# A change to a kernel

A Trainium2 kernel in raw Bass. Each change is traced through the code before it is run; then its result is given, and at the end why.

## The reference

~~~python
import numpy as np
import jax
import jax.numpy as jnp
def _softmax(x, axis=-1):
    return jax.nn.softmax(x, axis=axis)
def _gelu(x):
    return jax.nn.gelu(x, approximate=True)
def _silu(x):
    return jax.nn.silu(x)
def _sigmoid(x):
    return jax.nn.sigmoid(x)
def _layernorm(x, axis=-1, eps=1e-05):
    m = jnp.mean(x, axis=axis, keepdims=True)
    v = jnp.var(x, axis=axis, keepdims=True)
    return (x - m) / jnp.sqrt(v + eps)
def _scatter_add(tgt, idx, src, axis=0):
    return tgt.at[idx].add(src)
def _segment_sum(src, seg, n):
    return jax.ops.segment_sum(src, seg, n)
kernel_name = 'mk_prb_d1_jaxref_r4_58ec1c'
def setup_inputs(seed: int=0):
    np.random.seed(seed)
    _w = jnp.asarray
    def _L0_attn_setup():
        import jax, jax.numpy as jnp
        import numpy as np
        NUM_HEADS = 16
        D_MODEL = 256
        HEAD_DIM = D_MODEL // NUM_HEADS
        EPS = 1e-06
        def _feature_map(x):
            return jax.nn.elu(x) + 1.0
        key = jax.random.key(seed)
        ks = jax.random.split(key, 9)
        B, S, D = (4, 2048, D_MODEL)
        scale = 1.0 / np.sqrt(D)
        inputs_q = jax.random.normal(ks[0], (B, S, D), dtype=jnp.float32)
        Wq = jax.random.normal(ks[1], (D, D), dtype=jnp.float32) * scale
        Wk = jax.random.normal(ks[2], (D, D), dtype=jnp.float32) * scale
        Wv = jax.random.normal(ks[3], (D, D), dtype=jnp.float32) * scale
        Wo = jax.random.normal(ks[4], (D, D), dtype=jnp.float32) * scale
        bq = jnp.zeros((D,), jnp.float32)
        bk = jnp.zeros((D,), jnp.float32)
        bv = jnp.zeros((D,), jnp.float32)
        bo = jnp.zeros((D,), jnp.float32)
        return {'inputs_q': inputs_q, 'Wq': Wq, 'bq': bq, 'Wk': Wk, 'bk': bk, 'Wv': Wv, 'bv': bv, 'Wo': Wo, 'bo': bo}
    _L0_attn_in = _L0_attn_setup()
    def _L0_ffn_setup():
        import jax, jax.numpy as jnp
        import numpy as np
        MODEL_DIM = 256
        HIDDEN = 512
        NUM_GROUPS = 2
        EXPERTS_PER_GP = 4
        NUM_EXPERTS = NUM_GROUPS * EXPERTS_PER_GP
        TOP_K = 2
        B, T = (2, 512)
        def _swiglu(x):
            a, b = jnp.split(x, 2, axis=-1)
            return jax.nn.silu(a) * b
        key = jax.random.key(seed)
        ks = jax.random.split(key, 7)
        s = 0.02
        return {'x': jax.random.normal(ks[0], (B, T, MODEL_DIM), jnp.float32), 'w_in': jax.random.normal(ks[1], (HIDDEN * 2, MODEL_DIM), jnp.float32) * s, 'w_out': jax.random.normal(ks[2], (MODEL_DIM, HIDDEN), jnp.float32) * s, 'w1': jax.random.normal(ks[3], (HIDDEN * 2, MODEL_DIM), jnp.float32) * s, 'w2': jax.random.normal(ks[4], (NUM_EXPERTS, MODEL_DIM, HIDDEN), jnp.float32) * s, 'wg': jax.random.normal(ks[5], (NUM_GROUPS, MODEL_DIM), jnp.float32) * s, 'we': jax.random.normal(ks[6], (NUM_EXPERTS, MODEL_DIM), jnp.float32) * s, 'gb': jnp.zeros((NUM_GROUPS,), jnp.float32), 'eb': jnp.zeros((NUM_EXPERTS,), jnp.float32)}
    _L0_ffn_in = _L0_ffn_setup()
    _d = {'L0_attn_inputs_q': _L0_attn_in['inputs_q'], 'L0_attn_Wq': _L0_attn_in['Wq'], 'L0_attn_bq': _L0_attn_in['bq'], 'L0_attn_Wk': _L0_attn_in['Wk'], 'L0_attn_bk': _L0_attn_in['bk'], 'L0_attn_Wv': _L0_attn_in['Wv'], 'L0_attn_bv': _L0_attn_in['bv'], 'L0_attn_Wo': _L0_attn_in['Wo'], 'L0_attn_bo': _L0_attn_in['bo'], 'L0_ffn_w_in': _L0_ffn_in['w_in'], 'L0_ffn_w_out': _L0_ffn_in['w_out'], 'L0_ffn_w1': _L0_ffn_in['w1'], 'L0_ffn_w2': _L0_ffn_in['w2'], 'L0_ffn_wg': _L0_ffn_in['wg'], 'L0_ffn_we': _L0_ffn_in['we'], 'L0_ffn_gb': _L0_ffn_in['gb'], 'L0_ffn_eb': _L0_ffn_in['eb']}
    _x0 = _d['L0_attn_inputs_q']
    _d['L0_attn_inputs_q'] = jax.random.normal(jax.random.fold_in(jax.random.key(seed), 1), (16, 512, 256), dtype=_x0.dtype)
    del _x0
    return _d
def reference(L0_attn_inputs_q, L0_attn_Wq, L0_attn_bq, L0_attn_Wk, L0_attn_bk, L0_attn_Wv, L0_attn_bv, L0_attn_Wo, L0_attn_bo, L0_ffn_w_in, L0_ffn_w_out, L0_ffn_w1, L0_ffn_w2, L0_ffn_wg, L0_ffn_we, L0_ffn_gb, L0_ffn_eb):
    def _L0_attn_ref(inputs_q, Wq, bq, Wk, bk, Wv, bv, Wo, bo):
        import jax, jax.numpy as jnp
        import numpy as np
        NUM_HEADS = 16
        D_MODEL = 256
        HEAD_DIM = D_MODEL // NUM_HEADS
        EPS = 1e-06
        def _feature_map(x):
            return jax.nn.elu(x) + 1.0
        B, S, D = inputs_q.shape
        H, Dh = (NUM_HEADS, HEAD_DIM)
        q = (inputs_q @ Wq + bq).reshape(B, S, H, Dh)
        k = (inputs_q @ Wk + bk).reshape(B, S, H, Dh)
        v = (inputs_q @ Wv + bv).reshape(B, S, H, Dh)
        q = _feature_map(q)
        k = _feature_map(k)
        kv = jnp.einsum('bkhd,bkhm->bhdm', k, v)
        out = jnp.einsum('bqhd,bhdm->bqhm', q, kv)
        normalizer = jnp.einsum('bqhd,bkhd->bqh', q, k)
        normalizer = jnp.maximum(normalizer, EPS)
        out = out / normalizer[..., None]
        out = out.reshape(B, S, D)
        return out @ Wo + bo
    def _L0_ffn_ref(x, w_in, w_out, w1, w2, wg, we, gb, eb):
        import jax, jax.numpy as jnp
        import numpy as np
        MODEL_DIM = 256
        HIDDEN = 512
        NUM_GROUPS = 2
        EXPERTS_PER_GP = 4
        NUM_EXPERTS = NUM_GROUPS * EXPERTS_PER_GP
        TOP_K = 2
        B, T = (2, 512)
        def _swiglu(x):
            a, b = jnp.split(x, 2, axis=-1)
            return jax.nn.silu(a) * b
        Bs, Ts, C = x.shape
        S = Bs * Ts
        flat = x.reshape(S, C)
        shared = _swiglu(flat @ w_in.T) @ w_out.T
        g_probs = jax.nn.softmax(flat @ wg.T + gb, axis=-1)
        g_idx = jnp.argmax(g_probs, axis=-1)
        e_logits = flat @ we.T + eb
        egid = jnp.arange(NUM_EXPERTS) // EXPERTS_PER_GP
        masked = jnp.where(g_idx[:, None] == egid[None, :], e_logits, -jnp.inf)
        e_probs = jax.nn.softmax(masked, axis=-1)
        g_prob = jnp.take_along_axis(g_probs, g_idx[:, None], axis=1)
        p_expert = e_probs * g_prob
        topv, topi = jax.lax.top_k(p_expert, TOP_K)
        w_se = jnp.zeros((S, NUM_EXPERTS), x.dtype).at[jnp.arange(S)[:, None], topi].add(topv)
        h = _swiglu(flat @ w1.T)
        routed = jnp.zeros_like(shared)
        for e in range(NUM_EXPERTS):
            routed = routed + h * w_se[:, e:e + 1] @ w2[e].T
        return (shared + routed).reshape(Bs, Ts, C)
    x = L0_attn_inputs_q
    xn = _layernorm(x, axis=-1)
    x = x + _L0_attn_ref(xn, L0_attn_Wq, L0_attn_bq, L0_attn_Wk, L0_attn_bk, L0_attn_Wv, L0_attn_bv, L0_attn_Wo, L0_attn_bo) + _L0_ffn_ref(xn, L0_ffn_w_in, L0_ffn_w_out, L0_ffn_w1, L0_ffn_w2, L0_ffn_wg, L0_ffn_we, L0_ffn_gb, L0_ffn_eb)
    return x
_drawn_inputs = setup_inputs
def setup_inputs(seed=0):
    import zlib
    import numpy as np
    out = dict(_drawn_inputs(seed))
    spreads = {'L0_attn_bq': (0.0, 2.0),
     'L0_attn_bk': (0.0, 2.0),
     'L0_attn_bv': (0.0, 0.8),
     'L0_attn_bo': (0.0, 0.8),
     'L0_ffn_gb': (0.0, 0.8),
     'L0_ffn_eb': (0.0, 0.8)}
    factors = {'L0_attn_Wq': 55.32,
     'L0_attn_Wk': 28.52,
     'L0_ffn_w1': 8.0,
     'L0_ffn_w2': 8.0,
     'L0_ffn_wg': 8.0,
     'L0_ffn_we': 8.0,
     'L0_attn_Wv': 8.0,
     'L0_attn_Wo': 5.575,
     'L0_ffn_w_in': 8.0,
     'L0_ffn_w_out': 8.0}
    for name, (base, spread) in spreads.items():
        noise = np.random.default_rng([zlib.crc32(name.encode()), seed]).standard_normal(out[name].shape)
        drawn = base * np.exp(spread * noise) if base else spread * noise
        out[name] = jnp.asarray(drawn.astype(out[name].dtype))
    for name, factor in factors.items():
        out[name] = (out[name] * factor).astype(out[name].dtype)
    return out
~~~

## The kernel

This version passes the check below. Parts that the changes do not touch are left out, as marked.

~~~python
import numpy as np
import concourse.bass as bass
from concourse import mybir
from contextlib import ExitStack
def layer_program(nc, x, w_k, w_v, w_q, w_o, w_in, w_out, w_exp, w_rt, b_q, b_kl, b_o,
                  c_stay, c_round, out):
    f32, f32r, bf16, i32 = mybir.dt.float32, mybir.dt.float32r, mybir.dt.bfloat16, mybir.dt.int32
    ALU = mybir.AluOpType
    ACT = mybir.ActivationFunctionType
    AX = mybir.AxisListType.X
    P = 128
    HP = 32
    QG = P // HP
    B, S, D = 16, 512, 256
    N = B * S
    TB = S // P
    DC = D // P
    HC = 4
    E = 8
    NCLS = 12
    PAIRS = [(j, i) for j in range(4) for i in range(j + 1, 4)]
    NSLOT = 32
    TILES = (N + NCLS * (P - 1)) // P
    NH = (TILES + TB - 1) // TB
    NT = NH * TB
    GT = 2 * TB
    NG = (TILES + GT - 1) // GT
    LAST_TILES = TILES - (NG - 1) * GT
    CAP = N + P
    SENT = NCLS * CAP
    ROWS = SENT + P
    H1 = 512
    HR = H1 + 4
# ... lines 34 to 38 left out
    h_d = nc.dram_tensor("h_d", (ROWS, HR), f32, kind="Internal").ap()
    xn_d = nc.dram_tensor("xn_d", (S, D), f32, kind="Internal").ap()
    ctx = ExitStack()
    with ctx:
        def sb(name, shape, dt):
            return ctx.enter_context(nc.sbuf_tensor(name, shape, dt))
        def sem(name):
            return ctx.enter_context(nc.semaphore(name))
        def pair(name, shape):
            return sb(name + "_hi", shape, f32r), sb(name + "_lo", shape, f32r)
        KL = D + 10
# ... lines 50 to 62 left out
        wstage = sb("wstage", [P, 1024], f32)
# ... lines 64 to 66 left out
        xnT_hi, xnT_lo = pair("xnT", [P, DC, S])
# ... lines 68 to 73 left out
        h_hi, h_lo = pair("h", [P, HC, S])
# ... lines 75 to 89 left out
        triones = sb("triones", [P, 2, P], bf16)
# ... lines 91 to 123 left out
        oh = sb("oh", [P, TB, NSLOT], bf16)
        rank = sb("rank", [P, TB + 1, NSLOT], f32)
        run = sb("run", [P, NSLOT], f32)
        pos = sb("pos", [P, TB], f32)
        pos_i = sb("pos_i", [P, TB], i32)
        tok = sb("tok", [P, TB], f32)
        rows = hrow[:, :, H1:HR].bitcast(i32)
        cnt_i = sb("cnt_i", [P, NSLOT], i32)
        memb = sb("memb", [P, NSLOT], f32)
        memt = relut[:, 1, 256:256 + 3 * NSLOT].rearrange("p (n c) -> p n c", n=3)
        info = sb("info", [P, 4], f32)
        info_i = sb("info_i", [1, 3 * NT], i32)
# ... lines 136 to 142 stand in the diff
        hs = [hrow[:, t, 0:H1] for t in range(TB)]
        def phik(t):
            return hrow[:, t // 2, (t % 2) * D:(t % 2 + 1) * D]
        xn_blocks = xt[:, :, :].rearrange("p t d -> p (t d)").rearrange("p (b c k) -> p b c k", c=DC, k=32)
        xT = hrow[:, 0:DC, 0:S]
# ... lines 148 to 155 stand in the diff
        slot_ea = crow[:, 16 + NSLOT:16 + 2 * NSLOT]
        slot_eb = crow[:, 16 + 2 * NSLOT:16 + 3 * NSLOT]
        slot_rel = crow[:, 16 + 3 * NSLOT:16 + 4 * NSLOT]
        sums = relut[:, 1, 352:352 + 4 * NSLOT].rearrange("p (n c) -> p n c", n=2)
        part128 = cpart[:, 0:1]
# ... lines 161 to 164 left out
        bank = [ctx.enter_context(nc.psum_tensor(f"bank{i}", [P, 512], f32)) for i in range(8)]
# ... lines 166 to 186 left out
        wexp_split = sem("wexp_split")
# ... lines 188 to 194 left out
        rt_done = sem("rt_done")
# ... lines 196 to 221 left out
        oh_rdy = sem("oh_rdy")
# ... lines 223 to 226 left out
        rank_rd = sem("rank_rd")
# ... lines 228 to 237 left out
        infoi_rdy = sem("infoi_rdy")
        ends_rdy = sem("ends_rdy")
        zero_set = sem("zero_set")
        zero_st = sem("zero_st")
# ... lines 242 to 246 left out
        tab_ld = sem("tab_ld")
        h_ld = [sem(f"h_ld{t}") for t in range(TB)]
        out_st = [sem(f"out_st{t}") for t in range(GT)]
        idxc_rdy = sem("idxc_rdy")
        cur_rdy = sem("cur_rdy")
        tr_done = sem("tr_done")
        thi2 = sem("thi2")
        tlo2 = sem("tlo2")
# ... lines 255 to 261 left out
        def wait_apart(e, s, n):
            wait(e, s, n)
            if not isinstance(n, int):
                e.sem_inc(passed, 1)
        def rows_of(engine, first, n):
            return nc.values_load_multi_w_load_instructions(at_i[:, bass.ds(first, n)], [engine], min_val=0, max_val=SENT,
                                                            skip_runtime_bounds_check_because="tile_list sums one slot or none for each tile")[1]
        def first_row(b):
            return isinstance(b, int) and b == 0
# ... lines 271 to 299 left out
        def mm3(e, to, w_hi, w_lo, m_hi_, m_lo_, first_, last_, free=False):
            e.matmul(to, w_hi, m_hi_, start=first_, stop=False, skip_group_check=free)
            e.matmul(to, w_hi, m_lo_, start=False, stop=False, skip_group_check=free)
            return e.matmul(to, w_lo, m_hi_, start=False, stop=last_, skip_group_check=free)
        def pieces(e, at, t, first):
            for i in range(first, first + 2):
                e.dma_start(hb[t][32 * i:32 * i + 32, :].rearrange("p (b f) -> p b f", b=TB),
                            h_d[bass.ds(at, P), i * P:(i + 1) * P].rearrange("(b p) f -> p b f", b=TB)).then_inc(h_ld[t], 16)
        @block.sync
        def _(sp):
# ... lines 310 to 325 left out
            def next_rows(b):
# ... lines 327 to 329 left out
                for i in range(4):
                    sp.dma_start(xt[32 * i:32 * i + 32, :, :].rearrange("p t d -> p (t d)").rearrange("p (b f) -> p b f", f=D // 4),
                                 xn_d[:, i * (D // 4):(i + 1) * (D // 4)].rearrange("(b p) f -> p b f", p=32)).then_inc(xn_ld, 16)
            def load(b, last):
                def unit():
                    sp.dma_start(wstage[:, 0:UNIT], w_exp[:, bass.ds(b * UNIT + W1, UNIT)]).then_inc(w_ld, 16)
                if first_row(b):
                    sp.wait_ge(w1_split, 1)
                    loads(out_w_ld, [], stage_out)
                    sp.wait_ge(ffn_split, HC)
                    sp.dma_start(res[:, :, :], x_rows(0)).then_inc(r_ld, 16)
                    next_rows(0)
                    sp.wait_ge(ffn_split, HC + 1)
                    unit()
                else:
                    if not last:
# ... lines 346 to 348 left out
                    sp.dma_start(out_rows(b - 1), res[:, :, :]).then_inc(base_st, 16)
                    wait_apart(sp, base_st, 16 * b)
                    sp.dma_start(res[:, :, :], x_rows(b)).then_inc(r_ld, 16)
                    sp.wait_ge(wexp_split, b)
                    unit()
# ... lines 354 to 384 stand in the diff
                for t in (2, 3):
# ... lines 386 to 396 stand in the diff
                pe.wait_ge(stay_ld, 16)
                for t in range(TB):
                    pe.wait_ge(xn_rdy, t + 1)
                    for c in range(DC):
                        mm = pe.transpose(bank[2 + 2 * c][:, t * P:(t + 1) * P], phik(t)[:, c * P:(c + 1) * P], ident)
                        if t == TB - 1:
                            mm.then_inc(t_done, 1)
            def warm_up(n):
                pe.wait_ge(warm_set, 1)
                for _ in range(n):
                    pe.matmul(bank[7][:, 0:P], triones[:, 1, :], triones[:, 1, :], start=True, stop=True)
            w1_hi = wone_hi[:, :].rearrange("p (c n) -> p c n", c=DC)
            w1_lo = wone_lo[:, :].rearrange("p (c n) -> p c n", c=DC)
            def hidden(j, banks):
                for half in range(2):
                    lo = half * 512 + j * P
                    for c in range(DC):
                        mm = mm3(pe, bank[banks[half]][:, :], win_hi[:, c, lo:lo + P], win_lo[:, c, lo:lo + P],
                                 xnT_hi[:, c, :], xnT_lo[:, c, :], c == 0, c == DC - 1)
                mm.then_inc(hid_done, 1)
            def routed(t, banks):
                for half in range(2):
                    for c in range(DC):
# ... lines 420 to 425 stand in the diff
                        wait(pe, rg_rdy, TB * b)
                    x_hi, x_lo = xnT_hi[:, :, t * P:(t + 1) * P], xnT_lo[:, :, t * P:(t + 1) * P]
                    for c in range(DC):
                        if t == 0:
                            pe.wait_ge(tlo, DC * b + c + 1)
                        mm = mm3(pe, bank[t][:, 0:KL], x_hi[:, c, :], x_lo[:, c, :],
                                 wk_hi[:, c, 0:KL], wk_lo[:, c, 0:KL], c == 0, c == DC - 1)
                    mm.then_inc(k_done, 1)
                    if first_row(b) and t == 0:
# ... lines 435 to 437 left out
                    for c in range(DC):
                        mm = mm3(pe, bank[7 if t < 2 else 0][:, (t % 2) * D:(t % 2 + 1) * D], x_hi[:, c, :], x_lo[:, c, :],
                                 wv_hi[:, c, :], wv_lo[:, c, :], t % 2 == 0 and c == 0, c == DC - 1, True)
                    if t % 2 == 1:
                        mm.then_inc(v_done, 1)
                if first_row(b):
                    pe.wait_ge(w_split, 3)
                for o in range(DC):
                    if o == 1:
                        wait(pe, base_rdy, DC * b - 1)
                    for c in range(DC):
                        mm = mm3(pe, bank[4 + o][:, :], wq_hi[:, c, o * P:(o + 1) * P], wq_lo[:, c, o * P:(o + 1) * P],
                                 xnT_hi[:, c, :], xnT_lo[:, c, :], c == 0, c == DC - 1)
                    mm.then_inc(q_done, 1)
                if first_row(b):
# ... lines 453 to 459 left out
                for c in range(DC):
                    for t in range(TB):
                        for n in range(QG):
                            at = c * P + n * HP
                            mm = pe.matmul(bank[2][n * HP:(n + 1) * HP, c * (HP + 1):(c + 1) * (HP + 1)], phik(t)[:, at:at + HP],
                                           v[:, t, c, n, :], start=(c == 0 and t == 0), stop=(t == TB - 1), skip_group_check=True)
                mm.then_inc(acc_done, 1)
                if first_row(b):
                    pe.wait_ge(ffn_split, 2)
                hidden(1, (0, 1))
                if first_row(b):
                    pe.wait_ge(w1_split, 2)
                pe.wait_ge(eq_rdy, DC * (b + 1))
                routed(0, (3, 4))
                pe.wait_ge(oh_rdy, b + 1)
                W = NSLOT
                pe.matmul(bank[5][:, 256:256 + TB * W], triones[:, 0, :], oh[:, :, :].rearrange("p t c -> p (t c)"),
                          start=True, stop=False, skip_group_check=True)
                for n in range(TB, 0, -1):
                    o = 256 + (TB + 1 - n) * W
                    mm = pe.matmul(bank[5][:, o:o + n * W], triones[:, 1, :], oh[:, 0:n, :].rearrange("p t c -> p (t c)"),
                                   start=False, stop=(n == 1), skip_group_check=True)
                mm.then_inc(rt_done, 1)
                pe.wait_ge(phiq_rdy, DC * (b + 1))
                pe.wait_ge(kstep, KS * b + 2)
                pe.wait_ge(sil_rdy, HC * b + 1)
                for c in range(DC):
                    for t in range(TB):
                        mm = pe.matmul(bank[6][32 * t:32 * t + 32, 0:P], khead[:, c, :], phiq[:, c, t * P:(t + 1) * P],
                                       start=(c == 0), stop=(c == DC - 1))
                mm.then_inc(nb_done, 1)
                pe.wait_ge(kstep, KS * b + 3)
                pe.wait_ge(gate_rdy, HC * b + 1)
                routed(1, (7, 2))
                pe.wait_ge(gate_rdy, HC * b + 2)
# ... lines 495 to 497 left out
                if first_row(b):
# ... lines 499 to 501 left out
                for c in range(DC):
                    mm = pe.matmul(bank[4][:, c * D:(c + 1) * D], kvT[:, c, :], wo[:, c, :], start=True, stop=True)
                mm.then_inc(m_done, 1)
                pe.wait_ge(rn_rdy, b + 1)
                for c in range(DC):
                    mm = pe.matmul(bank[(6, 2)[c]][:, :], spread[:, c, :], qn_hi[:, 1, :], start=True, stop=True)
                    mm.then_inc(nb_done, 1)
# ... lines 509 to 512 left out
                if last:
                    pe.wait_ge(info_rdy, 1)
                    pe.wait_ge(mlo_rdy, B)
                    for n in range(3):
                        mm = pe.matmul(bank[4][0:1, n * NT:(n + 1) * NT], info[0:NT, n:n + 1], ident[0:NT, 0:NT],
                                       start=True, stop=True)
                    mm.then_inc(info_done, 1)
                pe.wait_ge(qn_rdy, DC * (b + 1))
                def y(t):
                    return bank[5 + t // 2][:, (t % 2) * D:(t % 2 + 1) * D]
                pe.wait_ge(rank_rd, b + 1)
                if first_row(b):
                    pe.wait_ge(ffn_split, HC + 1)
                for js in ((0, 1), (2,)):
                    pe.wait_ge(hlo_rdy, HC * b + js[-1] + 1)
                    for t in range(TB):
                        for j in js:
                            mm3(pe, y(t), h_hi[:, j, t * P:(t + 1) * P], h_lo[:, j, t * P:(t + 1) * P],
                                wout_hi[:, j, :], wout_lo[:, j, :], t % 2 == 0 and j == 0, False, True)
                pe.wait_ge(mlo_rdy, b + 1)
# ... lines 533 to 538 stand in the diff
                    mm = mm3(pe, y(t), h_hi[:, 3, t * P:(t + 1) * P], h_lo[:, 3, t * P:(t + 1) * P],
                             wout_hi[:, 3, :], wout_lo[:, 3, :], False, True, True)
                    if t % 2 == 1:
                        mm.then_inc(y_done, 1)
            warm_up(WARM)
            first_transposes()
            pe.wait_ge(w_split, 1)
            rounds(pe, batch, B)
            pe.wait_ge(wexp_split, B)
# ... lines 548 to 557 stand in the diff
                    at = [nc.snap(r, [mybir.EngineType.PE], min_val=0, max_val=(E - 1) * HC * D)
                          for r in expert_regs[2 * t:2 * t + 2]]
                    apart = last and t == tiles - 1
                    wait(pe, ysum, GT * g + t - (6 if apart else 7))
                    if first_row(g) and t in (5, 6):
                        pe.wait_ge(base_rdy, DC * B - 6 + t)
                    pe.wait_ge(tlo2, GT * g + t + 1)
# ... lines 565 to 579 stand in the diff
            def high_parts(stage):
                for buf, _, hi, _ in stage:
                    act.copy(hi, buf).then_inc(w_round, 1)
            def first_high():
                for c in range(DC):
                    act.wait_ge(t_done, c + 1)
                    act.copy(xnT_hi[:, c, :], bank[2 + 2 * c][:, :]).then_inc(thi, 1)
            def t_high(b):
                act.wait_ge(xT_rdy, 2 * b)
                act.wait_ge(hid_done, HC * b)
                act.wait_ge(rh_done, TB * b)
                for c in range(DC):
                    act.copy(xnT_hi[:, c, :], xT[:, c, :]).then_inc(thi, 1)
# ... lines 593 to 601 left out
            def silu(b, j, gate_bank):
                act.wait_ge(hid_done, HC * b + j + 1)
                wait(act, hlo_rdy, HC * b + j - 1)
                act.activation(gated[:, j % 2, :], bank[gate_bank][:, :], ACT.Silu).then_inc(sil_rdy, 1)
            def high(b, j):
                act.wait_ge(gate_rdy, HC * b + j + 1)
                act.copy(h_hi[:, j, :], gated[:, j % 2, :]).then_inc(hhi_rdy, 1)
            def routed_silu(b, t, gate_bank):
                act.wait_ge(rh_done, TB * b + t + 1)
                act.activation(hs[t], bank[gate_bank][:, :], ACT.Silu).then_inc(rsil_rdy, 1)
            def batch(b, last):
# ... lines 613 to 615 left out
                for i in range(2):
                    act.wait_ge(v_done, 2 * b + i + 1)
                    wait(act, acc_done, b)
                    act.copy(v[:, 2 * i:2 * i + 2, :, :, 0:HP].rearrange("p t c h n -> p (t c h) n"),
                             bank[7 if i == 0 else 0][:, :].rearrange("p (o n) -> p o n", n=HP)).then_inc(v_rdy, 1)
# ... lines 621 to 634 left out
                for o in range(DC):
                    act.wait_ge(q_done, DC * b + o + 1)
                    act.wait_ge(phik_rdy, 2 * b + o + 1)
                    act.activation(expt[:, o, :], bank[4 + o][:, :], ACT.Relu, bias=nbq[:, o:o + 1], scale=-1.0).then_inc(neg_rdy, 1)
# ... lines 639 to 659 left out
                act.copy(m_hi[:, :, :].rearrange("p c n -> p (c n)"), bank[4][:, :]).then_inc(mhi_rdy, 1)
                for c in range(DC):
                    act.wait_ge(qn_rdy, DC * b + c + 1)
                    act.copy(qn_hi[:, c, :], qn[:, c, :]).then_inc(qhi_rdy, 1)
# ... lines 664 to 667 left out
                if not last:
# ... lines 669 to 676 left out
            act.wait_ge(q_w_ld, 16)
            high_parts(stage_q)
            act.wait_ge(in_w_ld, 16 * 2)
            high_parts(stage_in)
            rounds(act, batch, B)
# ... lines 682 to 688 stand in the diff
                    rows_at = rows_of(mybir.EngineType.Activation, g * GT + TB, GT)
                for t in range(tiles):
                    if not first_row(g) or t > 1:
                        if first_row(g) and t == 2:
                            act.wait_ge(y_done, DC * B)
                        high_tile(t, g)
                    if not last:
                        pieces(act, rows_at[t], t % TB, 2)
            act.wait_ge(infoi_rdy, 1)
            act.wait_ge(zero_st, 16 * (NCLS + 1))
            act.wait_ge(hs_st, 16 * TB * B)
            act.wait_ge(xT_rdy, 2 * (B - 1))
            rows_at = rows_of(mybir.EngineType.Activation, 0, TB)
            pieces(act, rows_at[1], 1, 0)
            pieces(act, rows_at[1], 1, 2)
            act.wait_ge(qlo_rdy, DC * B)
            for t in range(2, TB):
                pieces(act, rows_at[t], t, 2)
            act.wait_ge(hid_done, HC * B)
            act.wait_ge(rh_done, TB * B)
# ... lines 709 to 712 left out
        def _(dve):
            LN_LINKS, RT_LINKS = 2, 21
            TOTAL = 1
# ... lines 716 to 743 left out
            def first_normalise():
                dve.wait_ge(rstd_rdy, 1)
                for t in range(TB):
                    dve.tensor_scalar(phik(t).rearrange("p (c i k) -> p c i k", c=DC, k=32),
                                      xt[:, t, :].rearrange("p (i c k) -> p c i k", c=DC, k=32),
                                      mv[:, t, 0:1], rstd[:, t:t + 1], ALU.subtract, ALU.mult).then_inc(xn_rdy, 1)
# ... lines 750 to 754 left out
            def first_low():
                for c in range(DC):
                    dve.wait_ge(thi, c + 1)
                    dve.tensor_tensor(xnT_lo[:, c, :], bank[2 + 2 * c][:, :], xnT_hi[:, c, :].bitcast(f32), ALU.subtract).then_inc(tlo, 1)
            def x_transposed(b, half):
# ... lines 760 to 762 left out
                dve.transpose(xT[:, :, half * 256:half * 256 + 256].rearrange("p c (b k) -> p b c k", k=32),
                              xn_blocks[:, 8 * half:8 * half + 8, :, :]).then_inc(xT_rdy, 1)
            def t_low(b):
                for c in range(DC):
                    dve.wait_ge(thi, DC * b + c + 1)
                    dve.tensor_tensor(xnT_lo[:, c, :], xT[:, c, :], xnT_hi[:, c, :].bitcast(f32), ALU.subtract).then_inc(tlo, 1)
            def base(b):
                dve.wait_ge(res_rdy, b + 1)
                for n in range(2):
                    dve.wait_ge(y_done, DC * b + n + 1)
                    two = res[:, 2 * n:2 * n + 2, :].rearrange("p t d -> p (t d)")
                    dve.tensor_tensor(two, two, bank[5 + n][:, :], ALU.add).then_inc(base_rdy, 1)
            def logits_in(b):
# ... lines 776 to 780 left out
                dve.tensor_tensor(l8, l8, lmax[:, :, 1:3].unsqueeze(3).broadcast_to([P, TB, 2, 4]), ALU.subtract).then_inc(lg_rdy, 1)
# ... lines 782 to 795 left out
            def best_two(b):
# ... lines 797 to 809 left out
                ins.then_inc(oh_rdy, 1)
            rank_bank = bank[5][:, 256:256 + 5 * NSLOT].rearrange("p (t c) -> p t c", c=NSLOT)
            def ranks_in(b):
                dve.wait_ge(rt_done, b + 1)
                dve.tensor_tensor(rank[:, :, :], rank_bank, run[:, :].unsqueeze(1).broadcast_to([P, TB + 1, NSLOT]),
                                  ALU.add).then_inc(rank_rd, 1)
            def table_rows(b):
                wait(dve, hs_st, 16 * TB * b)
                dve.wait_ge(rank_rd, b + 1)
# ... lines 819 to 831 left out
            def gate(b, j, up_bank):
                dve.wait_ge(sil_rdy, HC * b + j + 1)
                dve.tensor_tensor(gated[:, j % 2, :], gated[:, j % 2, :], bank[up_bank][:, :], ALU.mult).then_inc(gate_rdy, 1)
            def routed_gate(b, t, up_bank):
                dve.wait_ge(rsil_rdy, TB * b + t + 1)
                dve.tensor_tensor(hs[t], hs[t], bank[up_bank][:, :], ALU.mult).then_inc(rg_rdy, 1)
            def batch(b, last):
                start(LN_LINKS + PER * b)
                def k_in(t):
                    dve.wait_ge(k_done, TB * b + t + 1)
                    dve.tensor_tensor(kb[:, t, :], bank[t][:, 0:D], bk, ALU.add)
                    dve.tensor_tensor(lg[:, t, :], bank[t][:, D:KL], brt, ALU.add).then_inc(kb_rdy, 1)
                def phi_k(i):
# ... lines 845 to 847 left out
                    dve.scalar_tensor_tensor(hrow[:, i, 0:H1],
                                             kb[:, 2 * i:2 * i + 2, :].rearrange("p t n -> p (t n)"), 0.0,
                                             expt[:, i, :], ALU.max, ALU.add).then_inc(phik_rdy, 1)
                if not first_row(b):
                    if not last:
                        norm(b + 1)
                    base(b - 1)
                for t in range(TB):
                    k_in(t)
                    if first_row(b) and t == 2:
                        stats_in(1)
                    if first_row(b) and t == 3:
                        norm_out(1, True)
                    if t == 1 and not first_row(b) and not last:
# ... lines 862 to 866 left out
                wait(dve, rt_done, b)
                best_two(b)
                if first_row(b):
                    dve.wait_ge(ffn_split, HC)
                for o in range(DC):
                    dve.wait_ge(eq_rdy, DC * b + o + 1)
                    wait(dve, nb_done, 3 * (b - 1) + 1)
                    dve.tensor_tensor(phiq[:, o, :], expt[:, o, :], relut[:, o, :], ALU.add).then_inc(phiq_rdy, 1)
                acc = bank[2][:, 0:DC * (HP + 1)].rearrange("p (c n) -> p c n", c=DC)
                if first_row(b):
                    dve.wait_ge(out_w_ld, 16 * 3)
                dve.wait_ge(acc_done, b + 1)
                dve.tensor_copy(ksum[:, :], acc[:, :, HP]).then_inc(kstep, 1)
                dve.wait_ge(kstep, KS * b + 1)
                for c in range(DC):
                    ins = dve.tensor_scalar(khead[:, c, :], heads[:, c, :], ksum[:, c:c + 1], None, ALU.mult)
                ins.then_inc(kstep, 1)
                gate(b, 0, 7)
                for c in range(DC):
                    ins = dve.scalar_tensor_tensor(kvm[:, c, :], bv[:, c, :], ksum[:, c:c + 1], acc[:, c, 0:HP],
                                                   ALU.mult, ALU.add)
                ins.then_inc(kstep, 1)
                dve.wait_ge(kstep, KS * b + 3)
                dve.tensor_tensor(kvm[:, :, :], kvm[:, :, :], head.unsqueeze(1).broadcast_to([P, DC, HP]),
                                  ALU.mult).then_inc(kvm_rdy, 1)
                gate(b, 1, 1)
                ranks_in(b)
                if last:
                    dve.wait_ge(wexp_split, B)
                    dve.wait_ge(rank_rd, B)
                    dve.tensor_copy(ends, rank[0:1, TB, :]).then_inc(ends_rdy, 1)
                table_rows(b)
                dve.wait_ge(kvm_rdy, b + 1)
                wait(dve, m_done, b)
                for i in range(4):
                    rows = slice(HP * i, HP * i + HP)
                    ins = dve.transpose(kvT[rows, :, HP * i:HP * i + HP], kvm[rows, :, :])
                ins.then_inc(kvT_rdy, 1)
                routed_gate(b, 1, 2)
                dve.wait_ge(nb_done, 3 * b + 1)
                dve.tensor_scalar(rn, bank[6][:, 0:P], EPS_N, None, ALU.max).then_inc(kstep, 1)
# ... lines 908 to 917 left out
                if last:
                    tiles_of_slots()
                routed_gate(b, 3, 7)
                if last:
                    tile_list()
                for c in range(DC):
                    dve.wait_ge(nb_done, 3 * b + 2 + c)
                    dve.tensor_tensor(qn[:, c, :], phiq[:, c, :], bank[(6, 2)[c]][:, :], ALU.mult).then_inc(qn_rdy, 1)
                dve.wait_ge(mhi_rdy, b + 1)
                mflat = "p c n -> p (c n)"
                dve.tensor_tensor(m_lo[:, :, :].rearrange(mflat), bank[4][:, :], m_hi[:, :, :].rearrange(mflat).bitcast(f32),
                                  ALU.subtract).then_inc(mlo_rdy, 1)
                gate(b, 2, 1)
                if last:
                    dve.wait_ge(info_done, 1)
                    dve.tensor_copy(experts_i.rearrange("p t n -> p n t"), bank[4][0:1, 0:2 * NT].rearrange("p (n t) -> p n t", n=2))
                    dve.tensor_copy(at_i, bank[4][0:1, 2 * NT:3 * NT]).then_inc(infoi_rdy, 1)
                for c in range(DC):
                    dve.wait_ge(qhi_rdy, DC * b + c + 1)
                    dve.tensor_tensor(qn_lo[:, c, :], qn[:, c, :], qn_hi[:, c, :].bitcast(f32), ALU.subtract).then_inc(qlo_rdy, 1)
# ... lines 938 to 953 left out
            def tiles_of_slots():
                dve.wait_ge(v_link, LN_LINKS + PER * (B - 1) + RT_LINKS)
# ... lines 956 to 960 left out
                while k < NSLOT:
                    step(dve.tensor_tensor(sums[:, 1 - a, NSLOT:], sums[:, a, NSLOT:],
                                           sums[:, a, NSLOT - k:2 * NSLOT - k], ALU.add))
                    a, k = 1 - a, 2 * k
                assert a == TOTAL
            def tile_list():
                first, end = sums[:, TOTAL, NSLOT - 1:2 * NSLOT - 1], sums[:, TOTAL, NSLOT:]
                step(dve.tensor_scalar(memb[:, :], first, part, None, ALU.is_le))
                step(dve.scalar_tensor_tensor(memb[:, :], end, part, memb[:, :], ALU.is_gt, ALU.mult))
# ... lines 970 to 974 left out
                dve.tensor_scalar(info[:, 2:3], info[:, 2:3], float(SENT), None, ALU.add).then_inc(info_rdy, 1)
            def low_parts(stage, n):
                for buf, _, hi, lo in stage:
                    n += 1
                    dve.wait_ge(w_round, n)
                    ins = dve.tensor_tensor(lo, buf, hi.bitcast(f32), ALU.subtract)
                ins.then_inc(w_split, 1)
            def transposed(t, g):
                dve.wait_ge(h_ld[t % TB], 64 * (2 * g + t // TB + 1))
                wait(dve, tlo2, GT * g + t - 1)
                dve.transpose(hT[t % 2].rearrange("p j (b k) -> p b j k", b=TB),
# ... lines 986 to 992 stand in the diff
            start(0)
            norm(0)
            first_normalise()
            low_parts(stage_kv[0:2], 0)
# ... lines 997 to 1003 left out
            dve.tensor_copy(triones[:, 0, :], tri_f)
# ... lines 1005 to 1009 left out
            rounds(dve, batch, B)
            def add(t, g, n, to):
                wts = cur[:, t // TB, t % TB, :].bitcast(f32)
                if n == 0:
                    dve.tensor_scalar(ring[t], bank[to][:, 0:D], wts[:, 1:2], None, ALU.mult).then_inc(ystep, 1)
                else:
                    dve.scalar_tensor_tensor(ring[t], bank[to][:, D:2 * D], wts[:, 2:3], ring[t],
                                             ALU.mult, ALU.add).then_inc(ysum, 1)
            def ahead(step, t, g, last):
# ... lines 1019 to 1023 left out
            def group(g, last):
                tiles = LAST_TILES if last else GT
                for t in range(tiles):
# ... lines 1027 to 1030 left out
                    else:
                        dve.wait_ge(sw_done, GT * g + t + 1)
                    add(t, g, 0, t)
                    ahead(low, t + 3, g, last)
                    dve.wait_ge(ystep, GT * g + t + 1)
                    if last and t == tiles - 1:
                        dve.wait_ge(sw_done, GT * g + t + 1)
# ... lines 1038 to 1041 left out
            dve.wait_ge(base_st, 16 * B)
            dve.wait_ge(m_done, B)
            rounds(dve, group, NG)
        @block.gpsimd
        def _(pool):
            pool.memset(mhalf[:, :], -0.5).then_inc(pool_set, 1)
            pool.memset(rows[:, :, 3:4], 0).then_inc(pool_set, 1)
# ... lines 1049 to 1052 left out
            def low(j, n, hhi, hlo):
                pool.wait_ge(hhi, n + 1)
                for half in range(2):
                    cols = slice(half * 256, half * 256 + 256)
                    ins = pool.tensor_tensor(h_lo[:, j, cols], gated[:, j % 2, cols], h_hi[:, j, cols].bitcast(f32), ALU.subtract)
                ins.then_inc(hlo, 1)
            def split(n, to, cols):
                wait_apart(pool, w_ld, 16 * (n + 1))
                half = cols // 2
                for k in range(2):
                    ins = pool.tensor_copy(wexp_hi[:, bass.ds(to + k * half, half)], wstage[:, k * half:(k + 1) * half])
                ins.then_inc(g_link, 1)
                pool.wait_ge(g_link, n + 1)
                for k in range(2):
                    ins = pool.tensor_tensor(wexp_lo[:, bass.ds(to + k * half, half)], wstage[:, k * half:(k + 1) * half],
                                             wexp_hi[:, bass.ds(to + k * half, half)].bitcast(f32), ALU.subtract)
                ins.then_inc(wexp_split, 1)
            def batch(b, last):
                def scatter(d, src, t, done):
                    pool.indirect_dma_start(d, bass.IndirectOffsetOnAxis(ap=pos_i[:, t:t + 1], axis=0), src, None).then_inc(done, 16)
# ... lines 1073 to 1076 left out
                    ins.then_inc(res_rdy, 1)
                if not first_row(b):
                    if not last:
                        reciprocal_root(b + 1)
                    biased()
# ... lines 1082 to 1090 stand in the diff
                    wait_apart(pool, rg_rdy, TB * b + t + 1)
                    scatter(h_d, hrow[:, t, 0:HR], t, hs_st)
                wait_apart(pool, row_rdy, b + 1)
                for t in range(TB):
                    h_out(t)
                low(2, HC * b + 2, hhi_rdy, hlo_rdy)
                low(3, HC * b + 3, hhi_rdy, hlo_rdy)
                if first_row(b):
# ... lines 1099 to 1103 left out
            def low_part(buf, hi, lo, done):
                for b_, h_, l_ in zip(cut_in(buf, 4), cut_in(hi, 4), cut_in(lo, 4)):
                    ins = pool.tensor_tensor(l_, b_, h_.bitcast(f32), ALU.subtract)
# ... lines 1107 to 1109 left out
            def in_low(j):
                for buf, _, hi, lo in stage_in:
                    for at in (j * P, 512 + j * P):
                        ins = pool.tensor_tensor(lo[:, at:at + P], buf[:, at:at + P], hi[:, at:at + P].bitcast(f32), ALU.subtract)
# ... lines 1114 to 1126 left out
            def entries(g, half):
                wait_apart(pool, tab_ld, 16 * TB * (2 * g + half + 1))
                for t in range(TB):
                    wait_apart(pool, out_st[TB * half + t], 16 * g)
                pool.tensor_copy(cur[:, half, :, :], tab[:, bass.ds((2 * g + half) * TB, TB), :]).then_inc(cur_rdy, 1)
                wait_apart(pool, cur_rdy, 2 * g + half + 1)
                pool.tensor_copy(idx_cur[:, half, :], cur[:, half, :, 0]).then_inc(idxc_rdy, 1)
            def scatter(g, t):
                if t % TB == 0:
                    wait_apart(pool, idxc_rdy, 2 * g + t // TB + 1)
                wait_apart(pool, ysum, GT * g + t + 1)
                pool.indirect_dma_start(out, bass.IndirectOffsetOnAxis(ap=idx_cur[:, t // TB, t % TB:t % TB + 1], axis=0), ring[t], None,
                                        bounds_check=N - 1, oob_is_err=False, compute_op=ALU.add).then_inc(out_st[t], 16)
# ... lines 1140 to 1147 left out
            pool.wait_ge(base_st, 16 * B)
# ... lines 1149 to 1151 left out
def constants(bv):
    P, D, N = 128, 256, 8192
# ... lines 1154 to 1211 left out
~~~

## The check

Each version is built for the chip and then run in the instruction-level simulator with its race detector on. The run must end, and the outputs must be finite and agree with the reference within bounds. A version can fail by a data race, a semaphore race, a deadlock, NaN or inf, wrong values, a read of memory that it has not written, or a refusal by the build. The simulator fills memory that was never written with NaN and refuses most reads of bytes that still belong to an earlier tile.

## Change 1, to the kernel above

~~~diff
--- before.py
+++ after.py
@@ -136,7 +136,7 @@
         experts_i = info_i[:, 0:2 * NT].rearrange("p (t n) -> p t n", n=2)
         at_i = info_i[:, 2 * NT:3 * NT]
         ends = wstage[0:1, 4 * NT:4 * NT + NSLOT].bitcast(i32)
-        tails = wstage[:, 1024 - HR:1024]
+        tails = wstage[:, 1024 - 4:1024]
         tab = wstage[:, 0:4 * NT].bitcast(i32).rearrange("p (n w) -> p n w", w=4)
         cur = sb("cur", [P, 2, TB, 4], i32)
         idx_cur = sb("idx_cur", [P, 2, TB], i32)
@@ -148,8 +148,12 @@
         hb = [xt[:, 0:2, :].rearrange("p t d -> p (t d)"), xt[:, 2:4, :].rearrange("p t d -> p (t d)"),
               kb[:, 0:2, :].rearrange("p t d -> p (t d)"), kb[:, 2:4, :].rearrange("p t d -> p (t d)")]
         hT = [phiq[:, n, :].rearrange("p (j k) -> p j k", j=HC) for n in range(2)]
-        rh_hi = [xnT_hi[:, n, :].rearrange("p (j k) -> p j k", j=HC) for n in range(2)] + [h_hi[:, n, :].rearrange("p (j k) -> p j k", j=HC) for n in range(2)]
-        rh_lo = [xnT_lo[:, n, :].rearrange("p (j k) -> p j k", j=HC) for n in range(2)] + [h_lo[:, n, :].rearrange("p (j k) -> p j k", j=HC) for n in range(2)]
+        OFF = (4096 + 320) // 4
+        def tile_parts(x, h):
+            rows = [x[:, 0, :], x[:, 1, :], h[:, 0, :], h[:, 1, :]]
+            off = h[:, :, :].rearrange("p c s -> p (c s)")[:, OFF:OFF + H1]
+            return [n.rearrange("p (j k) -> p j k", j=HC) for n in rows + rows[0:3] + [off]]
+        rh_hi, rh_lo = tile_parts(xnT_hi, h_hi), tile_parts(xnT_lo, h_lo)
         ring = [res[:, t, :] for t in range(TB)] + [relut[:, t // 2, (t % 2) * D:(t % 2 + 1) * D] for t in range(TB)]
         pair_mask = crow[:, 0:16]
         slot_row = crow[:, 16:16 + NSLOT]
@@ -354,31 +358,33 @@
                     if not last:
                         next_rows(b)
             rounds(sp, load, B)
-            sp.wait_ge(zero_set, 3)
-            sp.dma_start(h_d[SENT:ROWS, :], tails).then_inc(zero_st, 16)
+            sp.wait_ge(zero_set, 2)
+            sp.dma_start(h_d[SENT:ROWS, H1:HR], tails).then_inc(zero_st, 16)
             sp.wait_ge(ends_rdy, 1)
             for g in range(2):
                 end = nc.values_load_multi_w_load_instructions(ends[:, 16 * g + 1:16 * g + 12], [mybir.EngineType.SP], min_val=0, max_val=SENT,
                                                                skip_runtime_bounds_check_because="a class ends inside its own rows")[1]
                 for j, i in PAIRS:
-                    sp.dma_start(h_d[bass.ds(end[4 * j + i - 1], P), :], tails).then_inc(zero_st, 16)
+                    sp.dma_start(h_d[bass.ds(end[4 * j + i - 1], P), H1:HR], tails).then_inc(zero_st, 16)
             sp.wait_ge(wexp_split, B)
             sp.wait_ge(infoi_rdy, 1)
             sp.wait_ge(zero_st, 16 * (NCLS + 1))
             sp.wait_ge(hs_st, 16 * TB * B)
             sp.wait_ge(xT_rdy, 2 * (B - 1))
-            def tiles_in(q):
-                wait_apart(sp, tab_ld, 16 * TB * q)
-                rows_at = rows_of(mybir.EngineType.SP, q * TB, TB)
-                for t in range(TB):
-                    wait_apart(sp, tr_done, TB * q + t - 3)
-                    pieces(sp, rows_at[t], t, 0)
-                    table_in(q, t, rows_at[t])
             def table_in(q, t, at):
                 sp.dma_start(tab[:, bass.ds(q * TB + t, 1), :].rearrange("p t w -> p (t w)"),
                              h_d[bass.ds(at, P), H1:HR].bitcast(i32)).then_inc(tab_ld, 16)
+            def tiles_in(q, ahead):
+                rows_at = rows_of(mybir.EngineType.SP, q * TB, 2 * TB if ahead else TB)
+                if ahead:
+                    wait_apart(sp, tab_ld, 16 * TB * (q + 1))
+                for t in range(TB):
+                    wait_apart(sp, tr_done, TB * q + t - 3)
+                    pieces(sp, rows_at[t], t, 0)
+                    if ahead:
+                        table_in(q + 1, t, rows_at[TB + t])
             def first_tiles():
-                rows_at = rows_of(mybir.EngineType.SP, 0, TB)
+                rows_at = rows_of(mybir.EngineType.SP, 0, 2 * TB)
                 pieces(sp, rows_at[0], 0, 0)
                 pieces(sp, rows_at[0], 0, 2)
                 sp.wait_ge(qlo_rdy, DC * B)
@@ -386,11 +392,15 @@
                     pieces(sp, rows_at[t], t, 0)
                 for t in range(TB):
                     table_in(0, t, rows_at[t])
+                sp.wait_ge(tab_ld, 16 * TB)
+                for t in range(TB):
+                    table_in(1, t, rows_at[TB + t])
             first_tiles()
             sp.wait_ge(base_rdy, DC * B)
             sp.dma_start(out_rows(B - 1), res[:, :, :]).then_inc(base_st, 16)
-            with sp.Fori(1, NH) as q:
-                tiles_in(q)
+            with sp.Fori(1, NH - 1) as q:
+                tiles_in(q, True)
+            tiles_in(NH - 1, False)
         @block.tensor
         def _(pe):
             def first_transposes():
@@ -420,6 +430,10 @@
                         mm = mm3(pe, bank[banks[half]][:, :], xnT_hi[:, c, t * P:(t + 1) * P], xnT_lo[:, c, t * P:(t + 1) * P],
                                  w1_hi[:, c, half * H1:(half + 1) * H1], w1_lo[:, c, half * H1:(half + 1) * H1], c == 0, c == DC - 1)
                 mm.then_inc(rh_done, 1)
+            expert_regs = [nc.alloc_registers(f"expert{n}", [mybir.EngineType.PE]) for n in range(2 * GT)]
+            def experts_in(q, half):
+                nc.regs_load(expert_regs[2 * TB * half:2 * TB * (half + 1)],
+                             experts_i[:, bass.ds(q * TB, TB), :].rearrange("p t n -> p (t n)"))
             def batch(b, last):
                 for t in range(TB):
                     if t == 0:
@@ -533,6 +547,10 @@
                 pe.wait_ge(qlo_rdy, DC * (b + 1))
                 pe.wait_ge(hlo_rdy, HC * (b + 1))
                 for t in range(TB):
+                    if last and t == 2:
+                        pe.wait_ge(infoi_rdy, 1)
+                        experts_in(0, 0)
+                        experts_in(1, 1)
                     for c in range(DC):
                         mm3(pe, y(t), qn_hi[:, c, t * P:(t + 1) * P], qn_lo[:, c, t * P:(t + 1) * P],
                             m_hi[:, c, :], m_lo[:, c, :], False, False, True)
@@ -548,10 +566,6 @@
             pe.wait_ge(infoi_rdy, 1)
             pe.wait_ge(rsil_rdy, TB * B)
             pe.wait_ge(rg_rdy, TB * B)
-            expert_regs = [nc.alloc_registers(f"expert{n}", [mybir.EngineType.PE]) for n in range(2 * GT)]
-            def experts_in(q, half):
-                nc.regs_load(expert_regs[2 * TB * half:2 * TB * (half + 1)],
-                             experts_i[:, bass.ds(q * TB, TB), :].rearrange("p t n -> p (t n)"))
             def group(g, last):
                 tiles = LAST_TILES if last else GT
                 for t in range(tiles):
@@ -565,15 +579,14 @@
                     for n in range(2):
                         for j in range(HC):
                             off = at[n] + j * D
-                            mm = mm3(pe, bank[t + n if apart else t][:, n * D:(n + 1) * D], rh_hi[t % TB][:, j, :], rh_lo[t % TB][:, j, :],
+                            mm = mm3(pe, bank[t + n if apart else t][:, n * D:(n + 1) * D], rh_hi[t][:, j, :], rh_lo[t][:, j, :],
                                      wexp_hi[:, bass.ds(off, D)], wexp_lo[:, bass.ds(off, D)],
                                      (n == 0 or apart) and j == 0, j == HC - 1, True)
-                        if n == 0 and t % TB == 0 and not last:
+                        if n == 0 and t % TB == 0 and not last and not (first_row(g) and t == 0):
                             experts_in(2 * g + t // TB + 1, 1 - t // TB)
                         if n == 0 and apart:
                             mm.then_inc(half_done, 1)
                     mm.then_inc(sw_done, 1)
-            experts_in(0, 0)
             rounds(pe, group, NG)
         @block.scalar
         def _(act):
@@ -682,7 +695,7 @@
             def high_tile(t, g):
                 act.wait_ge(tr_done, GT * g + t + 1)
                 wait(act, sw_done, GT * g + t - 3)
-                act.copy(rh_hi[t % TB], hT[t % 2]).then_inc(thi2, 1)
+                act.copy(rh_hi[t], hT[t % 2]).then_inc(thi2, 1)
             def group(g, last):
                 tiles = LAST_TILES if last else GT
                 if not last:
@@ -986,7 +999,7 @@
                               hb[t % TB].rearrange("p (b j k) -> p b j k", b=TB, j=HC)).then_inc(tr_done, 1)
             def low(t, g):
                 dve.wait_ge(thi2, GT * g + t + 1)
-                dve.tensor_tensor(rh_lo[t % TB], hT[t % 2], rh_hi[t % TB].bitcast(f32), ALU.subtract).then_inc(tlo2, 1)
+                dve.tensor_tensor(rh_lo[t], hT[t % 2], rh_hi[t].bitcast(f32), ALU.subtract).then_inc(tlo2, 1)
             dve.memset(triones[:, 1, :], 1.0).then_inc(warm_set, 1)
             dve.memset(v[:, :, :, :, HP:HP + 1].rearrange("p t c h n -> p (t c h) n"), 1.0)
             dve.memset(kvT[:, :, :], 0.0)
@@ -1082,9 +1095,8 @@
                     split(b, b * UNIT, UNIT)
                 if last:
                     pool.wait_ge(wexp_split, B)
-                    pool.memset(tails[:, 0:H1], 0.0).then_inc(zero_set, 1)
-                    pool.memset(tails[:, H1:H1 + 1].bitcast(i32), N).then_inc(zero_set, 1)
-                    pool.memset(tails[:, H1 + 1:HR], 0.0).then_inc(zero_set, 1)
+                    pool.memset(tails[:, 0:1].bitcast(i32), N).then_inc(zero_set, 1)
+                    pool.memset(tails[:, 1:4], 0.0).then_inc(zero_set, 1)
                 low(0, HC * b, hhi_rdy, hlo_rdy)
                 low(1, HC * b + 1, hhi_rdy, hlo_rdy)
                 def h_out(t):
~~~

### Trace

**1. Hunks in order.**
- `tails` shrinks from 516 columns of `wstage` (508:1024) to 4 (1020:1024).
- `rh_hi` and `rh_lo` grow from 4 to 8 views; the eighth is `off`, inside `h_hi`/`h_lo`.
- SP writes only columns `H1:HR` of the tail rows of `h_d`, and `zero_set` is awaited at 2.
- `table_in` runs one quad ahead, and the SP loop ends at `NH - 1` with a peeled last quad.
- `expert_regs` and `experts_in` move above `batch`, quads 0 and 1 load in the last batch, the load at group 0, t = 0 is skipped, and the load before `rounds` goes.
- `high_tile` and `low` index `rh_*[t]`.
- Pool does two memsets of `tails` instead of three.

**2. Constants.** TILES = (8192 + 12·127)//128 = 75. NH = 19, NT = 76, GT = 8, NG = 10, LAST_TILES = 3. SENT = 12·8320 = 99840, and ROWS = 99968.

**3. Eight views.** Do any two of them collide? Views 0, 1, 2, 3, 4, 5, 6 are x0, x1, h0, h1, x0, x1, h0. OFF = 4416//4 = 1104, so `off` covers flat h columns 1104:1616, inside rows 2 and 3. Rows 0 and 1 end at 1024, so they are disjoint from it. Reuse: tile 4 follows tile 0, tile 0 of the next group follows tile 4, and tiles 3 and 7 each follow themselves eight tiles later. `wait(act, sw_done, GT * g + t - 3)` means tile t−4 has finished its matmuls, which covers every distance of 4 or 8. The low half follows `thi2`, and so inherits that wait.

**4. First use of `off`.** Rows 2 and 3 of h are read by the last batch's output matmuls. For group 0, ACT runs `act.wait_ge(y_done, DC * B)` at t = 2, ahead of tile 7. Pool's `low` on rows 2 and 3 finished before PE passed `hlo_rdy, HC * (b + 1)`. DVE writes `rh_lo[7]` only after `thi2`. This closes. The body of `ahead` is left out, so whether it can hand `low` a t of 8 or more is not visible.

**5. Table prefetch.** Does `tab_ld` stay unambiguous? Quad 0 brings it to 64. `sp.wait_ge(tab_ld, 16 * TB)` precedes quad 1. At q = 1, SP waits for 128 and then issues quad 2; at q = 17 it waits for 1152 and issues quad 18. The peeled q = 18 issues none. Only one quad is in flight at any time, so Pool's `16 * TB * (2 * g + half + 1)` can be met only by the right quads. Rows read at q = 17 are 68:76, and NT is 76. Each quad writes its own columns of `tab`, within 0:304 of `wstage`. `ends` is 304:336 and `tails` is 1020:1024, so nothing overlaps.

**6. Peeled `tiles_in(18, False)`.** Its `tr_done` waits are 69, 70, 71 and 72, all below the 76 transposes. Could `hb[3]` be overwritten early? The load for tile 75 waits for 72 transposes, and the previous user of `hb[3]` was tile 71, the 72nd. This holds.

**7. Expert registers.** In the last batch at t = 2, PE waits `infoi_rdy`. DVE issues that increment before its `qlo_rdy` increments, and PE has already passed `qlo_rdy, DC * (b + 1)`. `info_done` came from earlier PE instructions. No cycle results. Half 0 holds quad 0 and half 1 holds quad 1. Group 0, t = 0 skips; t = 4 loads quad 2 into half 0. Group 1, t = 0 loads quad 3 into half 1. Group 8, t = 4 loads quad 18 for the last group. The order is right. Whether PE's register space suffices with these 16 is not shown.

**8. Tail memsets.** Columns 1020 (N as int) and 1021:1024 (zeros) give two increments, and SP waits for 2. `pool.wait_ge(wexp_split, B)` precedes them, so the staging data there is finished with. The 13 DMAs still give `16 * (NCLS + 1)` on `zero_st`. Counts agree.

**9. Content of the tail rows.** Who now writes columns 0:512 of `h_d[SENT:ROWS]` and of the 128 rows after each class's end? `scatter(h_d, hrow[:, t, 0:HR], t, hs_st)` writes only the 8192 token rows. The two changed DMAs write only `H1:HR`. `h_d` is `kind="Internal"`, and no printed line fills it otherwise. So those 512 columns are never written.

**10. Are they read?** `pieces` copies `h_d[bass.ds(at, P), i * P:(i + 1) * P]`, all 128 rows of a tile. A class whose count is not a multiple of 128 has a last tile reaching past its end. With 8192 tokens over 12 classes, partial tiles are practically certain. Tiles without a slot, tile 75 at least when it is unused, get `SENT` and consist wholly of such rows. The simulator holds NaN there, so `hb[t]` receives NaN.

**11. Where does the NaN go?** `dve.transpose` puts NaN in token columns of `hT`. `act.copy` copies it to `rh_hi[t]`, and `low` forms NaN − NaN. In `mm3` the tokens are the stationary operand's columns, so each NaN reaches only its own output partition; PSUM rows of padding tokens become NaN. `add` multiplies by weight 0, and NaN·0 is NaN, so `ring[t]` holds NaN there.

**12. Does it reach `out`?** The padding rows carry index N, and the scatter has `bounds_check=N - 1, oob_is_err=False`, so they are dropped. Real token rows never mix with them. The output would therefore be finite and right if NaN in between were tolerated. The check, however, names NaN and reads of unwritten memory as failures, and this version now reads unwritten DRAM and computes on it in every engine of the tail phase. The reads happen on any schedule.

**13. Weighing.** Views, semaphore counts, register order and the table prefetch close on printed lines. The one fault is the unwritten first 512 columns of tail rows, met first when a partial tile is loaded and then transposed, copied and multiplied as NaN. No earlier fault was found. It would surface as non-finite data on the way, or under a stricter naming as an uninitialised read. A pass remains possible if only the final outputs are tested for finiteness, because the out-of-range index drops every such row. The forecast is a failure by NaN on the way.

Verdict before the run: it produces NaN or inf (chance of passing: 30 in 100).

### Result

The version produced NaN or inf.

~~~text
NonfiniteError: h_d has 4224 nan elements, 25.78125%
~~~

## Trying a fix

Steps 9 and 10 found it. 4224 NaN at 25.78125% means 16384 elements, one 128 by 128 read of `h_d` by `pieces`; 4224 is 33 rows of 128. Shrinking `tails` to 4 columns left them unwritten, so zeros must again cover columns 0:H1.

~~~diff
--- before.py
+++ after.py
@@ -137,5 +137,5 @@
         at_i = info_i[:, 2 * NT:3 * NT]
         ends = wstage[0:1, 4 * NT:4 * NT + NSLOT].bitcast(i32)
-        tails = wstage[:, 1024 - 4:1024]
+        tails = wstage[:, 1024 - HR:1024]
         tab = wstage[:, 0:4 * NT].bitcast(i32).rearrange("p (n w) -> p n w", w=4)
         cur = sb("cur", [P, 2, TB, 4], i32)
@@ -359,6 +359,6 @@
                         next_rows(b)
             rounds(sp, load, B)
-            sp.wait_ge(zero_set, 2)
-            sp.dma_start(h_d[SENT:ROWS, H1:HR], tails).then_inc(zero_st, 16)
+            sp.wait_ge(zero_set, 3)
+            sp.dma_start(h_d[SENT:ROWS, :], tails).then_inc(zero_st, 16)
             sp.wait_ge(ends_rdy, 1)
             for g in range(2):
@@ -366,5 +366,5 @@
                                                                skip_runtime_bounds_check_because="a class ends inside its own rows")[1]
                 for j, i in PAIRS:
-                    sp.dma_start(h_d[bass.ds(end[4 * j + i - 1], P), H1:HR], tails).then_inc(zero_st, 16)
+                    sp.dma_start(h_d[bass.ds(end[4 * j + i - 1], P), :], tails).then_inc(zero_st, 16)
             sp.wait_ge(wexp_split, B)
             sp.wait_ge(infoi_rdy, 1)
@@ -1096,6 +1096,7 @@
                 if last:
                     pool.wait_ge(wexp_split, B)
-                    pool.memset(tails[:, 0:1].bitcast(i32), N).then_inc(zero_set, 1)
-                    pool.memset(tails[:, 1:4], 0.0).then_inc(zero_set, 1)
+                    pool.memset(tails[:, 0:H1], 0.0).then_inc(zero_set, 1)
+                    pool.memset(tails[:, H1:H1 + 1].bitcast(i32), N).then_inc(zero_set, 1)
+                    pool.memset(tails[:, H1 + 1:HR], 0.0).then_inc(zero_set, 1)
                 low(0, HC * b, hhi_rdy, hlo_rdy)
                 low(1, HC * b + 1, hhi_rdy, hlo_rdy)
~~~

All 516 columns of every tail row are written before `zero_st` reaches 208, which precedes every tile read. Three memsets match the wait for 3, and columns 508:1024 of `wstage` stay clear of `tab` and `ends`, which end at 336. The prefetch, the eight views and the early register loads remain. They passed the build, but a race in the tile phase could have been hidden by the early stop; the printed waits close, so a pass is likely. Chance of passing: 90 in 100.

The patched version passed the check.

The run confirms that writing the full tail rows before the tile reads cures the read; the patched version was not run on a chip. The eight views, the prefetch and the early register loads pass with it, though none was tested alone. The patch gives up the 4-column `tails` and its narrow DMAs. "zeros must again cover columns 0:H1" is too strong: `bounds_check=N - 1` drops these rows, so any finite fill whose products stay finite would do.

## Why change 1 failed

The deciding rule comes from the check: unwritten memory is NaN, and a load of unwritten DRAM on the way fails. Before the change, full-width rows from a `tails` zeroed in columns 0:H1, with `zero_st` awaited, protected the same `pieces`. By the code a chip would not be harmed: stationary columns give separate output rows, and padding rows carry index N, which `bounds_check=N - 1, oob_is_err=False` is there to drop. By the same lines the patch changes no row of `out` that is kept; what it removes is the read of unwritten memory. Not run on a chip.

The trace in hindsight. The forecast of a failure by NaN was right, and steps 9 and 10 decided it. The values of the trace agree when recounted: TILES 75, SENT 99840, `off` 1104:1616, `tab_ld` 1152 at q = 17, `tr_done` 69 to 72, quad 18 loaded at group 8.

The result settles step 13's doubt whether only the final outputs are tested: `h_d` itself is named. The arrival of NaN in `hb[t]` in step 10, its spread in steps 11 and 12, and the finite output forecast there, were not run. Step 12's "in every engine of the tail phase" is too wide: by the printed lines PE, ACT and DVE would compute on that data, while SP only loads it and Pool only issues the scatter of `ring`. Step 9 rested on no left-out line filling `h_d`, which the message bears out. Step 4 left the body of `ahead` open and step 7 the PE register space; the patched version keeps the eight views and the 16 registers and passes, so neither point is a fault in this check.

To carry over. When a change narrows the columns that a filler DMA writes into padding rows, compare them with every later read of those rows. A load of unwritten DRAM fails this check even if the bad rows are later dropped by index.
